# Start-up ordering on the Pool and Vector engines, warm-up transposes, the first group's token split, and the hand-off of router logits from shared feed-forward matmuls

A Trainium2 kernel in raw Bass, reviewed for correctness before it was run.

## The reference

~~~python
import numpy as np
import jax
import jax.numpy as jnp
def _softmax(x, axis=-1):
    return jax.nn.softmax(x, axis=axis)
def _gelu(x):
    return jax.nn.gelu(x, approximate=True)
def _silu(x):
    return jax.nn.silu(x)
def _sigmoid(x):
    return jax.nn.sigmoid(x)
def _layernorm(x, axis=-1, eps=1e-05):
    m = jnp.mean(x, axis=axis, keepdims=True)
    v = jnp.var(x, axis=axis, keepdims=True)
    return (x - m) / jnp.sqrt(v + eps)
def _scatter_add(tgt, idx, src, axis=0):
    return tgt.at[idx].add(src)
def _segment_sum(src, seg, n):
    return jax.ops.segment_sum(src, seg, n)
kernel_name = 'mk_flamingo_gated_d1_seqx_r8_33a254'
def setup_inputs(seed: int=0):
    np.random.seed(seed)
    _w = jnp.asarray
    def _rec_inputs():
        import jax
        import jax.numpy as jnp
        _rk = jax.random.key(seed)
        x = 0.0003765 + 1 * jax.random.normal(jax.random.fold_in(_rk, 1), (16, 128, 256), jnp.float32)
        _lenS = 128 - jax.random.randint(jax.random.fold_in(_rk, 7), (16,), 0, max(1, 128 // 4) + 1, jnp.int32)
        _lenS2 = 128 - jax.random.randint(jax.random.fold_in(_rk, 8), (16,), 0, max(1, 128 // 4) + 1, jnp.int32)
        _ctx_2048P = jax.random.normal(jax.random.fold_in(_rk, 11), (16, 16, 256), jnp.float32)
        _ctx_2048c = jax.random.dirichlet(jax.random.fold_in(_rk, 511), 0.3 * jnp.ones((16,), jnp.float32), (16, 128))
        _ctx_2048t = jnp.einsum('bsk,bkd->bsd', _ctx_2048c, _ctx_2048P)
        _ctx_2048t = _ctx_2048t * jax.lax.rsqrt(jnp.mean(jnp.square(_ctx_2048t)) + 1e-12) * 0.953939
        ctx_2048 = -0.000292821 + 1.00034 * (_ctx_2048t + 0.3 * jax.random.normal(jax.random.fold_in(_rk, 611), (16, 128, 256), jnp.float32))
        _g = jax.random.normal(jax.random.fold_in(_rk, 9001), (2, 1), jnp.float32)
        _g = jnp.sign(_g) * jnp.maximum(jnp.abs(_g), 1.0) + (_g == 0) * 1.0
        g_xattn = _g[0]
        g_ffn = _g[1]
        return (x, ctx_2048, g_xattn, g_ffn)
    x, ctx_2048, g_xattn, g_ffn = _rec_inputs()
    def _L0_xattn_setup():
        import jax, jax.numpy as jnp
        import numpy as np
        key = jax.random.key(seed)
        k1, k2, k3, k4, k5 = jax.random.split(key, 5)
        B, D_MODEL, L = (2, 128, 256)
        HEAD_DIM = 8
        H = D_MODEL // HEAD_DIM
        return {'k': jax.random.normal(k1, (B, D_MODEL, L), dtype=jnp.float32), 'v': jax.random.normal(k2, (B, D_MODEL, L), dtype=jnp.float32), 'q': jax.random.normal(k3, (B, D_MODEL, L), dtype=jnp.float32), 'ssm_kernel': jax.random.normal(k4, (H, L), dtype=jnp.float32), 'D': jax.random.normal(k5, (H,), dtype=jnp.float32), 'head_dim': HEAD_DIM}
    _L0_xattn_all = _L0_xattn_setup()
    _L0_xattn_in = {k: v for k, v in _L0_xattn_all.items() if k in ('ssm_kernel', 'D')}
    del _L0_xattn_all
    def _L0_ffn_setup():
        import jax, jax.numpy as jnp
        import numpy as np
        B, S, D = (4, 256, 256)
        E = 8
        H = 352
        CAP_F = 1.0
        def _moe(x, Wg, W1, W3, W2, sw1, sw3, sw2):
            b, sl, d = x.shape
            T = b * sl
            C = int(CAP_F * T / E)
            xt = x.reshape(T, d)
            probs = jax.nn.softmax(xt @ Wg, axis=-1)
            eidx = jnp.argmax(probs, axis=-1)
            gate = jnp.take_along_axis(probs, eidx[:, None], 1)[:, 0]
            oh = jax.nn.one_hot(eidx, E, dtype=jnp.int32)
            pos = (jnp.cumsum(oh, axis=0) * oh).sum(-1) - 1
            keep = pos < C
            flat = jnp.where(keep, eidx * C + pos, E * C)
            xd = jnp.zeros((E * C, d), x.dtype).at[flat].set(xt, mode='drop')
            xd = xd.reshape(E, C, d)
            h = jax.nn.silu(jnp.einsum('ecd,edh->ech', xd, W1)) * jnp.einsum('ecd,edh->ech', xd, W3)
            oe = jnp.einsum('ech,ehd->ecd', h, W2).reshape(E * C, d)
            out = jnp.take(oe, jnp.minimum(flat, E * C - 1), axis=0)
            out = out * (gate * keep.astype(x.dtype))[:, None]
            shared = jax.nn.silu(xt @ sw1) * (xt @ sw3) @ sw2
            return (out + shared).reshape(b, sl, d)
        key = jax.random.key(seed)
        ks = jax.random.split(key, 8)
        s = lambda fan: 1.0 / np.sqrt(fan)
        return {'x': jax.random.normal(ks[0], (B, S, D), jnp.float32), 'Wg': jax.random.normal(ks[1], (D, E), jnp.float32) * s(D), 'W1': jax.random.normal(ks[2], (E, D, H), jnp.float32) * s(D), 'W3': jax.random.normal(ks[3], (E, D, H), jnp.float32) * s(D), 'W2': jax.random.normal(ks[4], (E, H, D), jnp.float32) * s(H), 'sw1': jax.random.normal(ks[5], (D, H), jnp.float32) * s(D), 'sw3': jax.random.normal(ks[6], (D, H), jnp.float32) * s(D), 'sw2': jax.random.normal(ks[7], (H, D), jnp.float32) * s(H)}
    _L0_ffn_all = _L0_ffn_setup()
    _L0_ffn_in = {k: v for k, v in _L0_ffn_all.items() if k in ('Wg', 'W1', 'W3', 'W2', 'sw1', 'sw3', 'sw2')}
    del _L0_ffn_all
    return {'x': x, 'ctx_2048': ctx_2048, 'g_xattn': g_xattn, 'g_ffn': g_ffn, 'L0_xattn_ssm_kernel': _L0_xattn_in['ssm_kernel'], 'L0_xattn_D': _L0_xattn_in['D'], 'L0_ffn_Wg': _L0_ffn_in['Wg'], 'L0_ffn_W1': _L0_ffn_in['W1'], 'L0_ffn_W3': _L0_ffn_in['W3'], 'L0_ffn_W2': _L0_ffn_in['W2'], 'L0_ffn_sw1': _L0_ffn_in['sw1'], 'L0_ffn_sw3': _L0_ffn_in['sw3'], 'L0_ffn_sw2': _L0_ffn_in['sw2']}
def reference(x, ctx_2048, g_xattn, g_ffn, L0_xattn_ssm_kernel, L0_xattn_D, L0_ffn_Wg, L0_ffn_W1, L0_ffn_W3, L0_ffn_W2, L0_ffn_sw1, L0_ffn_sw3, L0_ffn_sw2):
    import jax
    import jax.numpy as jnp
    def _L0_xattn_ref(k, v, q, ssm_kernel, D, head_dim):
        import jax, jax.numpy as jnp
        import numpy as np
        B, HD, L = k.shape
        H = HD // head_dim
        fft_size = 2 * L
        k_ = k.reshape(B, H, head_dim, L)
        v_ = v.reshape(B, H, head_dim, L)
        q_ = q.reshape(B, H, head_dim, L)
        kv = jnp.einsum('bhil,bhjl->bijhl', k_, v_)
        kv_f = jnp.fft.rfft(kv, n=fft_size)
        kernel_f = jnp.fft.rfft(ssm_kernel, n=fft_size)
        y = jnp.fft.irfft(kv_f * kernel_f, n=fft_size)[..., :L]
        out = y + kv * D[None, None, None, :, None]
        out = jnp.einsum('bijhl,bhil->bjhl', out, q_)
        out = jnp.transpose(out, (0, 2, 1, 3)).reshape(B, H * head_dim, L)
        return out.astype(k.dtype)
    def _L0_ffn_ref(x, Wg, W1, W3, W2, sw1, sw3, sw2):
        import jax, jax.numpy as jnp
        import numpy as np
        B, S, D = (4, 256, 256)
        E = 8
        H = 352
        CAP_F = 1.0
        def _moe(x, Wg, W1, W3, W2, sw1, sw3, sw2):
            b, sl, d = x.shape
            T = b * sl
            C = int(CAP_F * T / E)
            xt = x.reshape(T, d)
            probs = jax.nn.softmax(xt @ Wg, axis=-1)
            eidx = jnp.argmax(probs, axis=-1)
            gate = jnp.take_along_axis(probs, eidx[:, None], 1)[:, 0]
            oh = jax.nn.one_hot(eidx, E, dtype=jnp.int32)
            pos = (jnp.cumsum(oh, axis=0) * oh).sum(-1) - 1
            keep = pos < C
            flat = jnp.where(keep, eidx * C + pos, E * C)
            xd = jnp.zeros((E * C, d), x.dtype).at[flat].set(xt, mode='drop')
            xd = xd.reshape(E, C, d)
            h = jax.nn.silu(jnp.einsum('ecd,edh->ech', xd, W1)) * jnp.einsum('ecd,edh->ech', xd, W3)
            oe = jnp.einsum('ech,ehd->ecd', h, W2).reshape(E * C, d)
            out = jnp.take(oe, jnp.minimum(flat, E * C - 1), axis=0)
            out = out * (gate * keep.astype(x.dtype))[:, None]
            shared = jax.nn.silu(xt @ sw1) * (xt @ sw3) @ sw2
            return (out + shared).reshape(b, sl, d)
        return _moe(x, Wg, W1, W3, W2, sw1, sw3, sw2)
    x = x + jnp.tanh(g_xattn[0]) * _L0_xattn_ref(ctx_2048, ctx_2048, _layernorm(x, axis=-1), L0_xattn_ssm_kernel, L0_xattn_D, 8)
    x = x + jnp.tanh(g_ffn[0]) * _L0_ffn_ref(_layernorm(x, axis=-1), L0_ffn_Wg, L0_ffn_W1, L0_ffn_W3, L0_ffn_W2, L0_ffn_sw1, L0_ffn_sw3, L0_ffn_sw2)
    return x
_drawn_inputs = setup_inputs
def setup_inputs(seed=0):
    import zlib
    import numpy as np
    out = dict(_drawn_inputs(seed))
    spreads = {}
    factors = {'L0_ffn_Wg': 8.0,
     'L0_ffn_W1': 8.0,
     'L0_ffn_W3': 7.643,
     'L0_ffn_W2': 7.608,
     'L0_ffn_sw1': 3.055,
     'L0_ffn_sw3': 2.849,
     'L0_ffn_sw2': 2.859}
    for name, (base, spread) in spreads.items():
        noise = np.random.default_rng([zlib.crc32(name.encode()), seed]).standard_normal(out[name].shape)
        drawn = base * np.exp(spread * noise) if base else spread * noise
        out[name] = jnp.asarray(drawn.astype(out[name].dtype))
    for name, factor in factors.items():
        out[name] = (out[name] * factor).astype(out[name].dtype)
    return out
~~~

## The kernel before

This version passed the check below.

Parts that the change does not touch are left out, as marked.

~~~python
from contextlib import ExitStack
import concourse.bass as bass
from concourse import mybir
F32 = mybir.dt.float32
F32R = mybir.dt.float32r
I32 = mybir.dt.int32
ALU = mybir.AluOpType
ACT = mybir.ActivationFunctionType
AX_X = mybir.AxisListType.X
P = 128
B, CH, L = 16, 128, 256
DH = 8
H = CH // DH
BLK = L // P
NG = 4
GB = B // NG
PL = BLK * GB
NPL = 36
KVH = NPL * PL
QPL = 12
CW = QPL * PL
E, HID, CAP = 8, 352, B * CH // 8
KPAD = L + P - 1
HC = (0, 128, HID - 128)
AGAIN = 2 * 128 - HC[2]
GUW, DW = 2 * 2 * HID, 3 * L
ROW = L + 2
HP = 3 * 128
SHW = 2 * 2 * HP
EPS = 1e-5
UNITS = H // 2
ROUNDED = (4, 5, 6, 7, 8, 10, 12, 14)
DOWN_SPLITS = [("shared", 4)] + [("expert", blk) for blk in ROUNDED if blk >= 8]
CONV = NG * UNITS
THREE_BANKS = 15
XRING, BRING = 4, 4
OUT_OF_RANGE = 4096.0
SPLIT_HIGH, SPLIT_SLOT = 9, 10
SETS = 5
SGS = 3
ROUTER_SLOT = 6
KVQ = 4 * KVH
KVRING = 5
REST_SLOT = 21
TERMS = 8
TURNS = 22
FULL_TERMS = 2
HEADS = 24
TROW = HEADS * 64
EXPERT_SPLIT_SLOT = CONV + 12
DOWN_SLOTS = {CONV + 5: 4, EXPERT_SPLIT_SLOT + 1: 8}
DOWN_LOW_SLOTS = {CONV + 5: 4, EXPERT_SPLIT_SLOT + 2: 8}
STEPS = {
    "ln1_stats": 1, "ln1_scale": 2, "ln1_apply": 2, "turn_q": 5,
    "turn_r0": 1, "turn_r1": 2, "residual0": 2, "residual1": 3, "ln2_stats": 3, "ln2_scale": 4, "ln2_apply": 5,
    "turn_xT": 6, "tokens_low": 7, "logits": 10, "exp": 10, "places": 12, "gate": 12, "scatter": 12,
}
FIRST_STEPS = {"ln2_stats": 3, "ln2_scale": 3, "ln2_apply": 4, "turn_xT": 7, "tokens_low": 8}
THIRD_STEPS = {"ln2_apply": 4, "logits": 9, "exp": 9, "places": 10, "gate": 10, "scatter": 10}
OWN_STEPS = (FIRST_STEPS, {}, THIRD_STEPS)
LAST_STEPS = {
    "turn_r0": 1, "turn_r1": 1, "residual0": 2, "residual1": 2, "ln2_stats": 2, "ln2_scale": 2, "ln2_apply": 2,
    "turn_xT": 4, "tokens_low": 5, "logits": 7, "exp": 7, "gate": 8, "places": 9, "scatter": 9,
}
SCATTER_REST = {24: 0, CONV: 1}
POOL_SUMS = [("ln1", g) for g in range(1, NG)]
PREPARING = ("ln1_stats", "ln1_scale", "ln1_apply", "turn_q")
def due(step, s):
    if step in PREPARING:
        g, late = divmod(s - STEPS[step], UNITS)
        return g + 1 if late == 0 and 0 < g + 1 < NG else -1
    if s == CONV + LAST_STEPS[step]:
        return NG - 1
    for g, own in enumerate(OWN_STEPS):
        if s == UNITS * (g + 1) + own.get(step, STEPS[step]):
            return g
    return -1
def kv_due(s):
    g, i = divmod(s, UNITS)
    return (g + 1, i // 2) if i % 2 == 0 and g + 1 < NG else (-1, 0)
def unit(s):
    g, i = divmod(s, UNITS)
# ... lines 83 to 110 left out
SHARED_AT = shared_uses()
SLOTS = max(SHARED_AT) + 1
XE_SLOT = SLOTS - 2
# ... lines 114 to 121 left out
FU = [SHARED_AT[s] for s in sorted(SHARED_AT)]
SHARED_USES = len(FU)
WIDE_USES = sum(s < CONV + 2 for s in SHARED_AT)
FU += expert_uses()
FU_AT = {use: n for n, use in enumerate(FU)}
GU_SEQ = [use for use in FU if use[0] == "gu"]
GU_NUM = {use: n for n, use in enumerate(GU_SEQ)}
SPLIT_SEQ = [use for use in GU_SEQ if use[1] in ROUNDED]
SPLIT_NUM = {use: n for n, use in enumerate(SPLIT_SEQ)}
# ... lines 131 to 146 left out
TP = transposing_uses()
TP_AT = {use: n for n, use in enumerate(TP)}
BY_ACT = {"q": True, "xT": False, "xe": False, "r": False, "logits": False, "pos": False}
def build(nc, x, ctxt, kpad, skip_d, g_x, g_f, wg, w1, w3, w2, sw1, sw3, sw2, out):
    xd = nc.dram_tensor("xd_scratch", (E * CAP, ROW), F32, kind="Internal").ap()
    kskip = nc.dram_tensor("kskip_scratch", (H, KPAD), F32, kind="Internal").ap()
    out_rows = out.rearrange("b c l -> (b c) l")
    with ExitStack() as ctx:
        def sb(name, shape, dt=F32):
            return ctx.enter_context(nc.sbuf_tensor(name, shape, dt))
        def sem(name):
            return ctx.enter_context(nc.semaphore(name))
        x_sb = sb("x_sb", [P, B, L])
        with ExitStack() as convolving:
            ct = convolving.enter_context(nc.sbuf_tensor("ct", [P, 2, H * CW], F32))
            toep = convolving.enter_context(nc.sbuf_tensor("toep", [P, H, L], F32))
# ... lines 163 to 175 left out
        with ExitStack() as early:
            qr = early.enter_context(nc.sbuf_tensor("qr", [P, 2, H * QPL * PL], F32))
# ... lines 178 to 236 left out
        z = [ctx.enter_context(nc.psum_tensor(f"z{i}", [P, 2, 512], F32)) for i in range(2)]
        fbz = ctx.enter_context(nc.psum_tensor("fbz", [P, 2, 512], F32))
        fb = [fbz[:, i, :] for i in range(2)]
        z_banks = [*z, fbz]
        tp = [ctx.enter_context(nc.psum_tensor(f"tp{i}", [P, 512], F32)) for i in range(2)]
        x_in = [sem(f"x_in{g}") for g in range(NG)]
        ctx_in = [sem(f"ctx_in{g}") for g in range(NG)]
        ctx_first = sem("ctx_first")
        toep_in = [sem(f"toep_in{k}") for k in range(4)]
        skip_in = sem("skip_in")
        x_half = sem("x_half")
        toep_first = sem("toep_first")
        d_in = sem("d_in")
        d_chosen = sem("d_chosen")
        spread = sem("spread")
        anti_turned = sem("anti_turned")
        diag_added = sem("diag_added")
        xn_dve = sem("xn_dve")
        small_in = sem("small_in")
        gates_in = sem("gates_in")
        gates_copied = sem("gates_copied")
        shared_gu_in = sem("shared_gu_in")
        shared_down_in = sem("shared_down_in")
        gu_in = [sem(f"gu_in{i}") for i in range(SETS)]
        down_in = [sem(f"down_in{i}") for i in range(SETS)]
        router_placed = sem("router_placed")
        lg_copied = sem("lg_copied")
        w_high = sem("w_high")
        w_low_dve = sem("w_low_dve")
        w_low_pool = sem("w_low_pool")
        xd_zeroed = sem("xd_zeroed")
        pool_consts = sem("pool_consts")
        dve_consts = sem("dve_consts")
        tanh_done = sem("tanh_done")
        skip_added = sem("skip_added")
        skip_stored = sem("skip_stored")
        kv_pool = sem("kv_pool")
        kv_dve = sem("kv_dve")
        kv_square = sem("kv_square")
        stats_done = sem("stats_done")
        rstd_done = sem("rstd_done")
        xn_done = sem("xn_done")
        xrow_done = sem("xrow_done")
        xrow_dve = sem("xrow_dve")
        q_done = sem("q_done")
        z_ready = sem("z_ready")
# ... lines 283 to 287 left out
        tp_free_dve = sem("tp_free_dve")
        f_ready = sem("f_ready")
        silu_done = sem("silu_done")
        x_high = sem("x_high")
        f_free = sem("f_free")
        hidden_high = sem("hidden_high")
        hidden_low = sem("hidden_low")
# ... lines 295 to 334 left out
        def rows(blk, c):
            return HID - 256 if blk >= 8 and c == 2 else P
        def hidden(blk, c):
            return hL[:, blk % 4, :] if c == 2 else hT[:, blk % 2, c, :]
        def hidden_free(eng, blk, c):
# ... lines 340 to 342 left out
            elif before >= 0:
                eng.wait_ge(f_ready, FU_AT[("y", before, 0)] + 1)
        def rounded_hidden(blk, c, low):
            return hid_tail[:, blk % 4, low, :] if c == 2 else hid_head[:, blk % 2, c, low, :]
# ... lines 347 to 355 left out
        NORM_AT = {what: n for n, what in enumerate(norms)}
# ... lines 357 to 361 left out
        def load_rows(sp, e):
# ... lines 363 to 365 left out
            if e >= XRING:
                sp.wait_ge(tp_ready, TP_AT[("xe", e - XRING, 0)] + 1)
                sp.wait_ge(tok_done, e - XRING + 1)
                sp.wait_ge(f_free, FU_AT[("y", 8 + e - XRING, 0)] + 1)
            sp.dma_start(xe[:, e % XRING, :, :],
                         xd[e * CAP:(e + 1) * CAP, :].rearrange("(t p) n -> p t n", p=P)).then_inc(xe_in[e % XRING], 16)
        def kv_planes(g, i, o, a, dims_kv, dims_ct):
            return (view(kv, (4 * g + i) % KVRING * KVQ + o, [[KVH, 4], *dims_kv]),
                    view(ct, (g % 2) * H * CW + 4 * quarter(g, i) * CW + a, [[CW, 4], *dims_ct]))
        def kv_products(eng, g, i, first, done):
            n = 4 - first
            dst, left = kv_planes(g, i, 64 * first, 0, [[64, n], [1, 64]], [[0, n], [1, 64]])
# ... lines 378 to 402 left out
        def _(sp):
            def load_ctx(g):
                if g >= 2:
                    sp.wait_ge(kv_pool, 4 * (g - 2) + 3)
                    sp.wait_ge(kv_square, 4 * (g - 2) + 3)
                    if g == 2:
                        sp.wait_ge(kv_dve, 1)
                sp.dma_start(ct[:, g % 2, :], ctxt[g]).then_inc(ctx_in[g], 16)
            def load_x(g):
# ... lines 412 to 435 left out
            def load_expert(e):
                if e == 0:
                    sp.wait_ge(tp_ready, TP_AT[("r", NG - 1, 1)] + 1)
                if e >= SETS:
                    sp.wait_ge(w_low_dve, e - SETS + 2)
                    sp.wait_ge(f_ready, FU_AT[("y", 8 + e - SETS, 0)] + 1)
                load_gu(gu_set[e % SETS], w1[e], w3[e], gu_in[e % SETS])
                load_tail(down_set[e % SETS], w2[e], down_in[e % SETS], 0)
# ... lines 444 to 467 left out
            for n in range(8):
                if n == 2:
                    for e in range(SETS):
                        load_expert(e)
                sp.wait_ge(f_free, FU_AT[("y", n, 0)] + 1)
                sp.dma_start(out[2 * n:2 * n + 2].rearrange("b c l -> c b l"),
                             x_sb[:, 2 * n:2 * n + 2, :]).then_inc(base_stored, 16)
# ... lines 475 to 484 left out
        def _(pool):
            linked = [0]
            def chain(ins):
                linked[0] += 1
                ins.then_inc(plink, 1)
                pool.wait_ge(plink, linked[0])
            def scale_and_bias(n):
                pool.wait_ge(stats_done, n + 1)
                if n >= 1:
                    norm_read(pool, n - 1)
                if norms[n] in POOL_SUMS:
                    chain(pool.tensor_scalar(veps[:, :], mv[:, :, 1], EPS, None, ALU.add))
                    pool.tensor_scalar(mneg[:, :], mv[:, :, 0], -1.0, None, ALU.mult)
                chain(pool.tensor_tensor(rstd[:, :], veps[:, :], mhalf[:, :], ALU.pow))
                pool.tensor_tensor(nbias[:, :], mneg[:, :], rstd[:, :], ALU.mult).then_inc(rstd_done, 1)
            chain(pool.memset(ident[:, :], 0.0))
            pool.affine_select(out=ident[:, :], in_=ident[:, :], compare_op=ALU.not_equal, fill=1.0, base=0,
                               pattern=[[-1, P]], channel_multiplier=1).then_inc(pool_consts, 1)
            chain(pool.memset(anti[:, :], 0.0))
            pool.affine_select(out=anti[:, :], in_=anti[:, :], compare_op=ALU.not_equal, fill=1.0, base=1 - P,
                               pattern=[[1, P]], channel_multiplier=1).then_inc(pool_consts, 1)
            chain(pool.memset(rstd[:, :], 1.0))
            chain(pool.tensor_tensor(rstd[:, :], rstd[:, :], rstd[:, :], ALU.pow))
            pool.wait_ge(dve_consts, 5)
            scale_and_bias(0)
            kv_place_free(pool, 0, 1)
            for c in range(1, 4):
                kv_products(pool, 0, c, 1, kv_pool)
            scale_and_bias(1)
            pool.affine_select(out=tri[:, :], in_=ones[:, :], compare_op=ALU.is_ge, fill=0.0, base=-1,
                               pattern=[[1, P]], channel_multiplier=-1).then_inc(pool_consts, 1)
            pool.iota(ebase[:, :, :], pattern=[[0, GB], [CAP, E]], base=0, channel_multiplier=0,
                      allow_small_or_imprecise_dtypes=True).then_inc(pool_consts, 1)
            pool.iota(prio[:, :, :], pattern=[[0, GB], [-1, E]], base=E, channel_multiplier=0,
                      allow_small_or_imprecise_dtypes=True).then_inc(pool_consts, 1)
            def fold(s):
                g, u = unit(s)
                pool.wait_ge(prods, s + 1)
                low, high = (view(terms, first_head(g, u) * 64 + i * 4 * TROW, [[TROW, 4], [1, 128]])
                             for i in range(2))
                pool.tensor_tensor(low, low, high, ALU.add).then_inc(folded, 1)
            def scatter(g, parts):
                for b in parts:
                    n = GB * g + b
                    pool.indirect_dma_start(
                        out=xd, out_offset=bass.IndirectOffsetOnAxis(ap=dest[:, n:n + 1], axis=0),
                        in_=xrow[:, g % 2, b, :], in_offset=None, bounds_check=E * CAP - 1,
                        oob_is_err=False).then_inc(scattered[g % 2], 16)
            def split_up():
                pool.wait_ge(w_high, 1)
                up = slice(2 * HP, 4 * HP)
                pool.tensor_tensor(wl_gu[0][:, up], shared_gu[:, up], plain(wh_gu[0][:, up]),
                                   ALU.subtract).then_inc(w_low_pool, 1)
            for s in range(SLOTS):
                g, i = kv_due(s)
                if g >= 0:
                    kv_place_free(pool, g, i)
                    kv_products(pool, g, i, 1, kv_pool)
                if 1 <= s <= CONV and unit(s - 1)[0] >= FULL_TERMS:
                    fold(s - 1)
                for what in ("ln1", "ln2"):
                    if due(what + "_scale", s) >= 0 and (what, due(what + "_scale", s)) != ("ln1", 1):
                        scale_and_bias(NORM_AT[(what, due(what + "_scale", s))])
                if s == SLOTS - 1:
                    pool.wait_ge(z_ready, CONV)
# ... lines 550 to 566 left out
            def gather(e):
# ... lines 568 to 571 left out
                if e >= BRING:
                    pool.wait_ge(f_free, FU_AT[("y", 8 + e - BRING, 0)] + 1)
                for t in range(2):
                    pool.indirect_dma_start(
# ... lines 576 to 579 left out
            for e in range(E):
                if e + 1 < E:
                    gather(e + 1)
                for t in range(2):
                    pool.wait_ge(f_free, FU_AT[("y", 8 + e, 0)] + 1 + (t if e == E - 1 else 0))
                    pool.indirect_dma_start(
                        out=out_rows, out_offset=bass.IndirectOffsetOnAxis(ap=tok[:, e, t:t + 1], axis=0),
# ... lines 587 to 589 left out
        def _(act):
# ... lines 591 to 626 left out
                               view(qr, o, [[QPL * PL, H], [1, 4 * PL]]), ACT.Copy).then_inc(q_done, 1)
            def xT_high(g):
                if g >= 2:
                    act.wait_ge(f_ready, gu_last(2 * (g - 2) + 1) + 1)
                for k in range(2):
                    n = TP_AT[("xT", g, k)]
                    act.wait_ge(tp_ready, n + 1)
                    act.activation(xTh[:, g % 2, k, :], tp[n % 2][:, :], ACT.Copy).then_inc(x_high, 1)
            def exponentials(g):
                act.wait_ge(shifted, g + 1)
                if g >= 1:
                    act.wait_ge(gate_done, g)
                act.activation(ex[:, :, :], sh[:, :, :], ACT.Exp).then_inc(exp_done, 1)
            def silu(n):
                kind, blk, c = FU[n]
                if kind != "gu":
                    return
                k = GU_NUM[FU[n]]
                act.wait_ge(f_ready, n + 1)
                if k >= SGS:
                    act.wait_ge(f_free, FU_AT[GU_SEQ[k - SGS]] + 1)
                bank, _ = f_bank(n)
                if blk < 8 and c == 2:
                    if blk >= 2:
                        act.wait_ge(tp_ready, TP_AT[("logits", blk // 2 - 1, 0)] + 1)
                    act.activation(lgT[:, blk % 2 * 256:(blk % 2 + 1) * 256], bank[0:E, 0:256],
                                   ACT.Copy).then_inc(lg_copied, 1)
                n = rows(blk, c)
                act.activation(sg[0:n, k % SGS, :], bank[0:n, 0:256], ACT.Silu).then_inc(silu_done, 1)
            def hidden_to_high(n):
                use = use_ahead(n)
                if use is None:
                    return
                _, blk, c = use
                act.wait_ge(f_free, FU_AT[use] + 1)
                act.wait_ge(z_ready, CONV)
                before = blk - (4 if c == 2 else 2)
                if before in ROUNDED:
                    act.wait_ge(f_ready, FU_AT[("y", before, 0)] + 1)
                k = rows(blk, c)
                act.activation(rounded_hidden(blk, c, 0)[0:k], hidden(blk, c)[0:k], ACT.Copy).then_inc(hidden_high, 1)
            def down_to_high(blk):
                w = down_number(blk)
                act.wait_ge(z_ready, CONV)
                if blk < 8:
                    act.wait_ge(shared_down_in, 32)
                else:
                    act.wait_ge(down_in[(blk - 8) % SETS], 32 * ((blk - 8) // SETS + 1))
                if w >= 2:
                    last = 7 if w == 2 else DOWN_SPLITS[w - 2][1]
                    act.wait_ge(f_ready, FU_AT[("y", last, 0)] + 1)
                act.activation(rounded_down(blk, 0), raw_down(blk), ACT.Copy).then_inc(down_high, 1)
            def xe_high(e):
                n = TP_AT[("xe", e, 0)]
                act.wait_ge(tp_ready, n + 1)
                act.wait_ge(f_ready, gu_last((5, 7)[e] if e < 2 else 8 + e - 2) + 1)
                act.activation(xTh[:, e % 2, :, 0:CAP], tp[n % 2][:, :].rearrange("p (k n) -> p k n", k=2),
                               ACT.Copy).then_inc(x_high, 1)
            def weights_high(w):
# ... lines 686 to 694 left out
                else:
                    act.wait_ge(f_ready, gu_last(8 + e - 2) + 1)
                act.activation(wh_gu[w % 2][:, 0:GUW], gu_set[e % SETS], ACT.Copy).then_inc(w_high, 1)
            act.dma_start(kp[:, :], kpad).then_inc(skip_in, 16)
            act.dma_start(dcol[:, :], bass.AP(skip_d.tensor, skip_d.offset, [[1, H], [1, 1]])).then_inc(skip_in, 16)
            act.dma_start(ct[:, 0, 0:4 * CW], ctxt[0, :, 0:4 * CW]).then_inc(ctx_first, 16)
            act.dma_start(gates[:, 0:1], bass.AP(g_x.tensor, g_x.offset, [[0, 1], [1, 1]])).then_inc(gates_in, 16)
            act.dma_start(gates[:, 1:2], bass.AP(g_f.tensor, g_f.offset, [[0, 1], [1, 1]])).then_inc(gates_in, 16)
# ... lines 703 to 711 left out
            for s in range(SLOTS):
# ... lines 713 to 718 left out
                if s in SHARED_AT:
                    hidden_to_high(FU_AT[SHARED_AT[s]])
                    silu(FU_AT[SHARED_AT[s]])
                if kv_due(s)[0] >= 0:
                    squares(*kv_due(s))
# ... lines 724 to 755 left out
        def _(dve):
# ... lines 757 to 853 left out
            def feed_forward(n):
                kind, blk, c = FU[n]
                bank, _ = f_bank(n)
                if kind == "gu":
# ... lines 858 to 861 left out
                    dve.tensor_tensor(hidden(blk, c)[0:n, :], bank[0:n, 256:512], sg[0:n, k % SGS, :],
                                      ALU.mult).then_inc(f_free, 1)
                elif blk < 8:
                    dve.wait_ge(f_ready, n + 1)
                    xb = x_sb[:, 2 * blk:2 * blk + 2, :].rearrange("p b l -> p (b l)")
                    dve.scalar_tensor_tensor(out=xb, in0=bank, scalar=tg[:, 1:2], in1=xb,
                                             op0=ALU.mult, op1=ALU.add).then_inc(f_free, 1)
                else:
                    e = blk - 8
                    dve.wait_ge(f_ready, n + 1)
                    dve.wait_ge(gathered[e % BRING], 32 * (e // BRING + 1))
                    if e >= 2:
                        dve.wait_ge(stored[e % 2], 32 * (e // 2))
                    for t in range(2):
                        last = n == len(FU) - 1
                        if last:
                            dve.wait_ge(f_ready, n + 1 + t)
                        ins = dve.scalar_tensor_tensor(
                            out=fin[:, e % 2, t, :], in0=last_bank(t)[:, 0:L] if last else bank[:, t * L:(t + 1) * L],
                            scalar=xe[:, e % XRING, t, L:L + 1], in1=bg[:, e % BRING, t, :],
                            op0=ALU.mult, op1=ALU.add)
                        if last or t == 1:
                            ins.then_inc(f_free, 1)
            def hidden_to_low(n):
                use = use_ahead(n)
# ... lines 887 to 915 left out
                v = xe[:, e % XRING, :, L + 1]
                chain(dve.tensor_scalar(tv[:, :], v, 0.0, OUT_OF_RANGE, ALU.is_equal, ALU.mult))
                ins = dve.scalar_tensor_tensor(out=tok[:, e, :], in0=tv[:, :], scalar=-1.0, in1=v,
                                               op0=ALU.add, op1=ALU.add)
                ins.then_inc(tok_done, 1)
                dve.wait_ge(tok_done, e + 1)
            dve.memset(mhalf[:, :], -0.5).then_inc(dve_consts, 1)
            dve.memset(ones[:, :], 1.0).then_inc(dve_consts, 1)
            dve.memset(zeros, 0.0).then_inc(dve_consts, 1)
            dve.memset(acc[:, 0, :], 0.0).then_inc(dve_consts, 1)
            dve.memset(shared_down[0:AGAIN, 2 * L:3 * L], 0.0).then_inc(dve_consts, 1)
            dve.memset(pads, 0.0).then_inc(dve_consts, 1)
            dve.wait_ge(dve_consts, 5)
            dve.wait_ge(skip_in, 32)
            dve.tensor_tensor(kp[:, P - 1:P], kp[:, P - 1:P], dcol[:, :], ALU.add).then_inc(skip_added, 1)
            dve.wait_ge(pool_consts, 1)
            dve.tensor_scalar(d_of[:, :], ident[0:H, 0:2], dcol[:, 0:1], None, ALU.mult).then_inc(d_chosen, 1)
            norm_stats(0)
            dve.wait_ge(ctx_first, 16)
            kv_products(dve, 0, 0, 0, kv_dve)
            dve.wait_ge(rstd_done, 1)
            for b in range(2, GB):
                ins = dve.tensor_scalar(xn[:, b, :], x_sb[:, b, :], rstd[:, b:b + 1], nbias[:, b:b + 1], ALU.mult, ALU.add)
            ins.then_inc(xn_dve, 1)
            dve.wait_ge(anti_turned, 1)
            dve.wait_ge(d_in, 1)
            dve.wait_ge(toep_first, 16)
            for h in range(2):
                dve.scalar_tensor_tensor(out=toep[:, h, 0:P], in0=fb[0][:, 0:P], scalar=d_bc[:, h:h + 1],
                                         in1=toep[:, h, 0:P], op0=ALU.mult, op1=ALU.add).then_inc(diag_added, 1)
            for s in range(SLOTS):
                for k in range(2):
                    if due(f"residual{k}", s) >= 0:
                        first_residual(due(f"residual{k}", s), k)
                    g = due("residual0", s)
                    if g in (0, NG - 1) and k == 0:
                        dve.wait_ge(rstd_done, NORM_AT[("ln2", g)])
                        for b in range(2):
                            dve.bn_stats(stats[:, b, :], x_sb[:, GB * g + b, :])
                    if due("tokens_low", s) >= 0:
                        turned_low(due("tokens_low", s), k)
                if due("ln2_stats", s) in (0, NG - 1):
                    norm_stats(NORM_AT[("ln2", due("ln2_stats", s))], 2)
                if due("gate", s) == NG - 1:
                    gate(NG - 1)
# ... lines 961 to 964 left out
                if s in SHARED_AT:
                    hidden_to_low(FU_AT[SHARED_AT[s]])
                    feed_forward(FU_AT[SHARED_AT[s]])
                if due("ln1_stats", s) >= 1:
                    dve.wait_ge(x_in[due("ln1_stats", s)], 16)
                    norm_stats(NORM_AT[("ln1", due("ln1_stats", s))])
                if due("ln2_stats", s) in (1, 2):
                    norm_stats(NORM_AT[("ln2", due("ln2_stats", s))])
                if due("logits", s) >= 0:
                    choose(due("logits", s))
                if 0 <= due("places", s) < NG - 1:
                    slot_of_token(due("places", s))
                if due("ln2_apply", s) == NG - 1:
                    last_norm()
                if 0 <= due("gate", s) < NG - 1:
# ... lines 980 to 991 left out
            for n in range(SHARED_USES, len(FU)):
                kind, blk, c = FU[n]
                hidden_to_low(n)
                feed_forward(n)
                if kind == "gu" and c == 2 and blk > 8 and blk in ROUNDED:
                    down_to_low(blk)
                if kind == "gu" and c == 0 and 10 <= blk + 1 < 16:
                    weights_low(blk + 1 - 7)
                if kind == "gu" and c == 1 and 10 <= blk + 1 < 16:
                    expert_tokens_low(blk + 1 - 8)
                    tokens_of_slots(blk + 1 - 8)
        @block.tensor
        def _(pe):
            def convolve(s):
                g, u = unit(s)
                i = s % UNITS // 2
                if g == 0 and i == 0:
                    pe.wait_ge(kv_dve, 1)
                else:
                    pe.wait_ge(kv_pool, 4 * g + i)
# ... lines 1012 to 1021 left out
                for k in range(2):
# ... lines 1023 to 1027 left out
                    mm = pe.matmul(zs[:, k, 0:KVH], toep[:, h, 0:P], view(kv, o, [[1, KVH]]),
                                   start=False, stop=True, skip_group_check=True)
                mm.then_inc(z_ready, 1)
            def turn_q(g):
                pe.wait_ge(xn_done, g + 1)
                if g == 0:
                    pe.wait_ge(xn_dve, 1)
                for k in range(BLK):
                    n = TP_AT[("q", g, k)]
                    tp_wait(pe, n)
                    for b in range(GB):
                        mm = pe.transpose(tp[n % 2][:, b * P:(b + 1) * P], xn[:, b, k * P:(k + 1) * P], ident[:, :])
                    mm.then_inc(tp_ready, 1)
            def turn_r(g, k):
                pe.wait_ge(prods, UNITS * (g + 1))
# ... lines 1043 to 1046 left out
                for j in range(2 * BLK):
                    b, blk = 2 * k + j // BLK, j % BLK
                    for t in range(terms_of(g)):
                        src = view(terms, t * TROW + first_head(g, 0) * 64 + blk * GB + b, [[PL, CH]])
                        mm = pe.matmul(tp[n % 2][:, j * P:(j + 1) * P], src, ident[:, :], is_transpose=True,
                                       start=(t == 0), stop=(t == terms_of(g) - 1))
                mm.then_inc(tp_ready, 1)
            def turn_xT(g):
                pe.wait_ge(xrow_done, g + 1)
                if g == NG - 1:
                    pe.wait_ge(xrow_dve, 1)
                for k in range(2):
                    n = TP_AT[("xT", g, k)]
                    tp_wait(pe, n)
                    for b in range(GB):
                        mm = pe.transpose(tp[n % 2][:, b * P:(b + 1) * P],
                                          xrow[:, g % 2, b, k * P:(k + 1) * P], ident[:, :])
                    mm.then_inc(tp_ready, 1)
            def wait_xT(g):
                pe.wait_ge(tp_free_dve, sum(not BY_ACT[k[0]] for k in TP[:TP_AT[("xT", g, 1)] + 1]))
            def logits(g):
# ... lines 1068 to 1070 left out
                for b in range(GB):
                    mm = pe.transpose(tp[n % 2][:, b * E:(b + 1) * E], lgT[:, b * P:(b + 1) * P], ident[0:E, 0:E])
                mm.then_inc(tp_ready, 1)
            def places(g):
                n = TP_AT[("pos", g, 0)]
# ... lines 1076 to 1084 left out
            def feed_forward(n):
# ... lines 1086 to 1089 left out
                elif before >= 0:
                    pe.wait_ge(f_free, before + 1)
                else:
                    pe.wait_ge(prods, THREE_BANKS)
                e = blk - 8
                if kind == "gu":
                    w = max(0, e + 1)
                    if c == (2 if e < 0 else 0):
                        if e < 0:
                            wait_xT(blk // 2)
                            pe.wait_ge(w_low_pool, 1)
                        else:
                            pe.wait_ge(tp_free_dve, sum(not BY_ACT[k[0]] for k in TP[:TP_AT[("xe", e, 0)] + 1]))
                        pe.wait_ge(w_low_dve, w + 1)
                    place = blk // 2 % 2 if e < 0 else e % 2
                    first = (blk % 2) * 256 if e < 0 else 0
                    for m in range(2):
                        for k in range(2):
                            col = (m * 2 + k) * (HP if e < 0 else HID) + c * P
                            for j, (wt, xt) in enumerate(((wh_gu, xTh), (wl_gu, xTh), (wh_gu, xTl))):
                                mm = pe.matmul(bank[0:rows(blk, c), m * 256:(m + 1) * 256],
                                               wt[w % 2][:, col:col + rows(blk, c)],
                                               xt[:, place, k, first:first + 256],
                                               start=(k == 0 and j == 0), stop=(k == 1 and j == 2))
                    mm.then_inc(f_ready, 1)
                elif n == len(FU) - 1:
                    pe.wait_ge(down_in[e % SETS], 32 * (e // SETS + 1))
                    pe.wait_ge(f_free, f_bank(n + 1)[1] + 1)
                    for t, c in ((0, 0), (0, 1), (1, 0), (0, 2), (1, 1), (1, 2)):
                        pe.wait_ge(f_free, FU_AT[("gu", blk, c)] + 1)
                        mm = pe.matmul(last_bank(t)[:, 0:L], hidden(blk, c)[0:rows(blk, c), t * P:(t + 1) * P],
                                       down_set[e % SETS][0:rows(blk, c), c * L:(c + 1) * L],
                                       start=(c == 0), stop=(c == 2))
                        if c == 2:
                            mm.then_inc(f_ready, 1)
                elif blk in ROUNDED:
                    halves_ready(pe, blk)
                    pe.wait_ge(down_low, down_number(blk) + 1)
                    for t in range(2):
                        for c in range(3):
                            for j, (h_low, d_low) in enumerate(((0, 0), (0, 1), (1, 0))):
                                mm = pe.matmul(bank[:, t * L:(t + 1) * L],
                                               rounded_hidden(blk, c, h_low)[0:rows(blk, c), t * P:(t + 1) * P],
                                               rounded_down(blk, d_low, c * L, L)[0:rows(blk, c), :],
                                               start=(c == 0 and j == 0), stop=(c == 2 and j == 2))
                    mm.then_inc(f_ready, 1)
                else:
                    pe.wait_ge(f_free, gu_last(blk) + 1)
                    if e < 0:
                        pe.wait_ge(shared_down_in, 32)
# ... lines 1140 to 1142 left out
                    for t in range(2):
                        for c in range(3):
                            mm = pe.matmul(bank[:, t * L:(t + 1) * L],
                                           hidden(blk, c)[0:rows(blk, c), t * P:(t + 1) * P],
                                           down[0:rows(blk, c), c * L:(c + 1) * L], start=(c == 0), stop=(c == 2))
                    mm.then_inc(f_ready, 1)
            def turn_xe(e):
                n = TP_AT[("xe", e, 0)]
                tp_wait(pe, n)
                pe.wait_ge(xe_in[e % XRING], 16 * (e // XRING + 1))
                for k in range(2):
                    for t in range(2):
                        mm = pe.transpose(tp[n % 2][:, k * CAP + t * P:k * CAP + (t + 1) * P],
                                          xe[:, e % XRING, t, k * P:(k + 1) * P], ident[:, :])
                mm.then_inc(tp_ready, 1)
            pe.wait_ge(pool_consts, 2)
            pe.transpose(fb[0][:, 0:P], anti[:, :], ident[:, :]).then_inc(anti_turned, 1)
            def turns(n):
                for _ in range(n):
                    pe.transpose(tp[1][:, 0:P], ident[:, :], ident[:, :])
            turns(TURNS)
            pe.wait_ge(dve_consts, 2)
            pe.wait_ge(d_chosen, 1)
            pe.matmul(fb[1][:, 0:2], ones[0:H, :], d_of[:, :], start=True, stop=True).then_inc(spread, 1)
            turns(TURNS)
            turn_q(0)
            convolve(0)
            pe.wait_ge(d_in, 1)
            pe.wait_ge(gates_in, 32)
            pe.matmul(fb[1][:, 2:4], ones[0:1, :], gates[:, :], start=True, stop=True).then_inc(spread, 1)
            for s in range(SLOTS):
                if 1 <= s < CONV:
                    convolve(s)
                if s in SHARED_AT:
                    feed_forward(FU_AT[SHARED_AT[s]])
                if due("logits", s) >= 0:
                    logits(due("logits", s))
                for k in range(2):
                    if due(f"turn_r{k}", s) >= 0:
                        turn_r(due(f"turn_r{k}", s), k)
                for step, work in (("turn_q", turn_q), ("turn_xT", turn_xT), ("places", places)):
                    if due(step, s) >= 0:
                        work(due(step, s))
                if s >= XE_SLOT:
                    turn_xe(s - XE_SLOT)
            for n in range(SHARED_USES, len(FU)):
                kind, blk, c = FU[n]
                feed_forward(n)
                if kind == "gu" and c == 1 and 10 <= blk + 1 < 16:
                    turn_xe(blk + 1 - 8)
def lay_out(a):
# ... lines 1194 to 1206 left out
def kernel(**inputs):
# ... lines 1208 to 1211 left out
    args = [nc.dram_tensor(name, v.shape, F32, kind="ExternalInput").ap() for name, v in arrays.items()]
    out = nc.dram_tensor("out", (B, CH, L), F32, kind="ExternalOutput").ap()
# ... lines 1214 to 1217 left out
~~~

## The change

The change shortens waits at the start of the kernel and around the first tokens. Vector normalises its half of the first group before it forms the first products, Pool builds its constants before it waits for the second group's statistics, fewer warm-up transposes run, and the first group's low token halves are taken one slot earlier. For the shared feed-forward, a new semaphore `router_ready` fires once the gate half (`m == 0`) of the `c == 2` use is complete. The Scalar engine can then copy the router logits into `lgT` while the Tensor engine computes the other half.

~~~diff
--- before.py
+++ after.py
@@ -42,9 +42,9 @@
 KVQ = 4 * KVH
 KVRING = 5
 REST_SLOT = 21
 TERMS = 8
-TURNS = 22
+TURNS, TURNS_BEHIND = 22, 13
 FULL_TERMS = 2
 HEADS = 24
 TROW = HEADS * 64
 EXPERT_SPLIT_SLOT = CONV + 12
@@ -54,9 +54,9 @@
     "ln1_stats": 1, "ln1_scale": 2, "ln1_apply": 2, "turn_q": 5,
     "turn_r0": 1, "turn_r1": 2, "residual0": 2, "residual1": 3, "ln2_stats": 3, "ln2_scale": 4, "ln2_apply": 5,
     "turn_xT": 6, "tokens_low": 7, "logits": 10, "exp": 10, "places": 12, "gate": 12, "scatter": 12,
 }
-FIRST_STEPS = {"ln2_stats": 3, "ln2_scale": 3, "ln2_apply": 4, "turn_xT": 7, "tokens_low": 8}
+FIRST_STEPS = {"ln2_stats": 3, "ln2_scale": 3, "ln2_apply": 4, "turn_xT": 7, "tokens_low": 7}
 THIRD_STEPS = {"ln2_apply": 4, "logits": 9, "exp": 9, "places": 10, "gate": 10, "scatter": 10}
 OWN_STEPS = (FIRST_STEPS, {}, THIRD_STEPS)
 LAST_STEPS = {
     "turn_r0": 1, "turn_r1": 1, "residual0": 2, "residual1": 2, "ln2_stats": 2, "ln2_scale": 2, "ln2_apply": 2,
@@ -260,8 +260,9 @@
         gu_in = [sem(f"gu_in{i}") for i in range(SETS)]
         down_in = [sem(f"down_in{i}") for i in range(SETS)]
         router_placed = sem("router_placed")
         lg_copied = sem("lg_copied")
+        router_ready = sem("router_ready")
         w_high = sem("w_high")
         w_low_dve = sem("w_low_dve")
         w_low_pool = sem("w_low_pool")
         xd_zeroed = sem("xd_zeroed")
@@ -509,15 +510,15 @@
             scale_and_bias(0)
             kv_place_free(pool, 0, 1)
             for c in range(1, 4):
                 kv_products(pool, 0, c, 1, kv_pool)
-            scale_and_bias(1)
             pool.affine_select(out=tri[:, :], in_=ones[:, :], compare_op=ALU.is_ge, fill=0.0, base=-1,
                                pattern=[[1, P]], channel_multiplier=-1).then_inc(pool_consts, 1)
             pool.iota(ebase[:, :, :], pattern=[[0, GB], [CAP, E]], base=0, channel_multiplier=0,
                       allow_small_or_imprecise_dtypes=True).then_inc(pool_consts, 1)
             pool.iota(prio[:, :, :], pattern=[[0, GB], [-1, E]], base=E, channel_multiplier=0,
                       allow_small_or_imprecise_dtypes=True).then_inc(pool_consts, 1)
+            scale_and_bias(1)
             def fold(s):
                 g, u = unit(s)
                 pool.wait_ge(prods, s + 1)
                 low, high = (view(terms, first_head(g, u) * 64 + i * 4 * TROW, [[TROW, 4], [1, 128]])
@@ -641,17 +642,18 @@
                 kind, blk, c = FU[n]
                 if kind != "gu":
                     return
                 k = GU_NUM[FU[n]]
-                act.wait_ge(f_ready, n + 1)
-                if k >= SGS:
-                    act.wait_ge(f_free, FU_AT[GU_SEQ[k - SGS]] + 1)
                 bank, _ = f_bank(n)
                 if blk < 8 and c == 2:
+                    act.wait_ge(router_ready, blk + 1)
                     if blk >= 2:
                         act.wait_ge(tp_ready, TP_AT[("logits", blk // 2 - 1, 0)] + 1)
                     act.activation(lgT[:, blk % 2 * 256:(blk % 2 + 1) * 256], bank[0:E, 0:256],
                                    ACT.Copy).then_inc(lg_copied, 1)
+                act.wait_ge(f_ready, n + 1)
+                if k >= SGS:
+                    act.wait_ge(f_free, FU_AT[GU_SEQ[k - SGS]] + 1)
                 n = rows(blk, c)
                 act.activation(sg[0:n, k % SGS, :], bank[0:n, 0:256], ACT.Silu).then_inc(silu_done, 1)
             def hidden_to_high(n):
                 use = use_ahead(n)
@@ -930,14 +932,14 @@
             dve.tensor_tensor(kp[:, P - 1:P], kp[:, P - 1:P], dcol[:, :], ALU.add).then_inc(skip_added, 1)
             dve.wait_ge(pool_consts, 1)
             dve.tensor_scalar(d_of[:, :], ident[0:H, 0:2], dcol[:, 0:1], None, ALU.mult).then_inc(d_chosen, 1)
             norm_stats(0)
-            dve.wait_ge(ctx_first, 16)
-            kv_products(dve, 0, 0, 0, kv_dve)
             dve.wait_ge(rstd_done, 1)
             for b in range(2, GB):
                 ins = dve.tensor_scalar(xn[:, b, :], x_sb[:, b, :], rstd[:, b:b + 1], nbias[:, b:b + 1], ALU.mult, ALU.add)
             ins.then_inc(xn_dve, 1)
+            dve.wait_ge(ctx_first, 16)
+            kv_products(dve, 0, 0, 0, kv_dve)
             dve.wait_ge(anti_turned, 1)
             dve.wait_ge(d_in, 1)
             dve.wait_ge(toep_first, 16)
             for h in range(2):
@@ -1110,8 +1112,10 @@
                                 mm = pe.matmul(bank[0:rows(blk, c), m * 256:(m + 1) * 256],
                                                wt[w % 2][:, col:col + rows(blk, c)],
                                                xt[:, place, k, first:first + 256],
                                                start=(k == 0 and j == 0), stop=(k == 1 and j == 2))
+                        if m == 0 and e < 0 and c == 2:
+                            mm.then_inc(router_ready, 1)
                     mm.then_inc(f_ready, 1)
                 elif n == len(FU) - 1:
                     pe.wait_ge(down_in[e % SETS], 32 * (e // SETS + 1))
                     pe.wait_ge(f_free, f_bank(n + 1)[1] + 1)
@@ -1163,9 +1167,9 @@
             turns(TURNS)
             pe.wait_ge(dve_consts, 2)
             pe.wait_ge(d_chosen, 1)
             pe.matmul(fb[1][:, 0:2], ones[0:H, :], d_of[:, :], start=True, stop=True).then_inc(spread, 1)
-            turns(TURNS)
+            turns(TURNS_BEHIND)
             turn_q(0)
             convolve(0)
             pe.wait_ge(d_in, 1)
             pe.wait_ge(gates_in, 32)
~~~

## The check

The check is the build for the chip, then a run in the instruction-level simulator with its race detector on. The run must end, and the outputs must be finite and agree with the reference within bounds. The ways it can end:

A. it passes
B. a data race: two accesses to the same memory (SBUF, PSUM or DRAM) that nothing orders, a PSUM bank conflict among them
C. a semaphore race: a wait that different increments can meet, or an increment or clear that is not ordered with a wait and can change what the wait sees
D. deadlock or hang: instructions wait on each other for ever, whether the build finds the cycle, the simulator stops, or the run times out
E. NaN or inf turns up in an output or on the way
F. wrong values: finite, but they differ from the reference by more than the check allows
G. a read of memory that was never written or still holds another tile's data, or an access out of bounds
H. the build refuses the kernel: no space, an operand or instruction that the hardware rules do not allow, or a check of the builder such as low-precision accumulation
I. the chip stops the program with an error

## The review, before the run

**Router hand-off (least trusted).** `fbz` is `[P, 2, 512]` in F32, so `fb[i]` is 512 words, exactly one 2 KiB PSUM bank. A shared `gu` use fills `bank[..., m * 256:(m + 1) * 256]` with six matmuls for `m = 0` and six for `m = 1`, so both halves share that bank.

Before the change, the copy `act.activation(lgT[...], bank[0:E, 0:256], ACT.Copy)` came after `act.wait_ge(f_ready, n + 1)`, which fires after all twelve matmuls. Now it comes after `act.wait_ge(router_ready, blk + 1)`, which fires after six. PE goes straight on to the `m = 1` matmuls, and no PE wait stands between the two halves.

The Scalar read of columns 0:256, partitions 0–7, is therefore unordered against PE writes to columns 256:512, partitions 0–127. The columns are disjoint, but the bank and quadrant 0 are the same. The Trainium skill's PSUM page says that two engines on one bank × quadrant collide even at disjoint columns, and that the guard must be by bank, not by address. The first `m = 1` matmul also has `start=True`, whose zero region is the whole bank, including the columns being read.

Six 256-column matmuls remain when the semaphore fires, so the overlap is real in time. It happens for all eight shared blocks.

The rest of the kernel keeps away from this. The last expert splits `t` over `last_bank(t)` so that Vector reads one bank while PE fills another. The gates matmul into `fb[1][:, 2:4]` comes after `pe.wait_ge(d_in, 1)`, although columns 0:2 are all that the earlier matmul wrote there.

**`router_ready` counts.** There is one increment per shared block (`e < 0 and c == 2`), eight in all, against a wait of `blk + 1`. PE is the only incrementer, so the count is sound if the blocks run in order. `lgT` reuse keeps its `tp_ready` wait on the logits transposes. Silu still waits for `f_ready` and the `sg` ring. The bank is released through `silu_done` and then `f_free`, and the copy precedes Silu on the same engine as before.

**`tokens_low` 8 → 7 for group 0.** `UNITS` is 8, so Vector now calls `turned_low(0, k)` at slot 15, the slot of `turn_xT(0)`. PE reaches that after `convolve(15)`, whose `z` bank should need products only up to slot 12, issued by Vector in earlier slots. The TP uses before it, `q(2)` at slot 13, are evacuated by ACT. Vector frees `tp` banks in the same order: residuals at 10 and 11, xT at 15, the next residual at 18. A cycle would need a shared use on PE at slot 15, before the transposes. `shared_uses` is not shown; logits at slot 18 make 16 or 17 the likely start.

**Vector prologue.** `xn` for `b` 2–3 needs `rstd_done >= 1`. Pool produces that from `stats_done` and `dve_consts`, neither of which depends on `kv_dve`. PE takes `turn_q(0)` before `convolve(0)`, which waits for `kv_dve`. There is no cycle, and `ctx_first` is still waited for before the products.

**Pool prologue.** `tri`, `ebase` and `prio` do not depend on the statistics. `pool_consts` rises in the same order. `ones` is covered by `dve_consts >= 5`. `scale_and_bias(1)` still calls `norm_read` before it overwrites `rstd` and `nbias`, and `plink` is counted in program order.

**Warm-up.** The second run of transposes drops from 22 to 13. They write only `tp[1]`, raise no semaphore and are read by nobody, so only timing changes.

**Numerics, shapes, space.** No operand, dtype or layout changes. One semaphore is added. The logits are complete after the `m = 0` stop, so the values themselves should be right; the problem is the shared bank.

Chances: A 21%, B 67%, C 2%, D 5%, E 1%, F 1%, G 1%, H 1%, I 1%.

Forecast: B

## The result

The version failed with a data race.

~~~text
PsumBankConflict: PSUM bank conflict (core 0): Activation READ(fbz) and the earlier PE WRITE(fbz) both use PSUM bank 4, partitions 0-31, and nothing orders them: the earlier instruction is PE instruction #214 and engine Activation is only synchronized with PE instructions through #208. Two engines may not access one 2048-byte PSUM bank within the same 32-partition quadrant at the same time, reads included and whether or not their bytes overlap (here partitions 0-127 on PE and 0-7 on Activation): the bank is one single-ported RAM per partition and the hardware does not arbitrate. On trn2 the NEFF runs to completion and NRT reports TRAINIUM_NC_ERROR_TYPE_PSUM_COLLISION (NRT_EXEC_COMPLETED_WITH_ERR, code 1004), a colliding read can return corrupted data and a colliding Activation or DVE write is mostly dropped; measured for every pairing of a PE write, an Activation read or write and a DVE read or write in one block, clean across quadrants and across banks. Order the two with a semaphore wait, or put them on different banks. (neuron-cc's scheduler fences such pairs, in a pass concourse does not run; Tile serializes the accesses to each PSUM bank.)
Prior Instruction I-2193 :  PE Matmult out=[dt.float32@fbz_set+256:[[1024, 128], [1, 256]]] in=[dt.float32r@xTl_set+512:[[2048, 128], [1, 256]], dt.float32r@wh_gu0_set+1408:[[1536, 128], [1, 128]]] start_tensor_calc=False stop_tensor_calc=True tile_size=(128, 128) tile_position=(0, 0)  update:S[f_ready]++1
Current Instruction I-610 : ACT Activation wait:S[router_ready]>=1 out=[dt.float32@lgT_set:[[512, 8], [1, 256]]] in=[dt.float32@fbz_set:[[1024, 8], [1, 256]], 0, 1, 0] func=ActivationFunctionType.Copy  update:S[lg_copied]++1
~~~

## The repair

A later version passed the same check. Against the failing version:

~~~diff
--- before.py
+++ after.py
@@ -255,19 +255,18 @@
         small_in = sem("small_in")
         gates_in = sem("gates_in")
         gates_copied = sem("gates_copied")
         shared_gu_in = sem("shared_gu_in")
         shared_down_in = sem("shared_down_in")
         gu_in = [sem(f"gu_in{i}") for i in range(SETS)]
         down_in = [sem(f"down_in{i}") for i in range(SETS)]
         router_placed = sem("router_placed")
         lg_copied = sem("lg_copied")
-        router_ready = sem("router_ready")
         w_high = sem("w_high")
         w_low_dve = sem("w_low_dve")
         w_low_pool = sem("w_low_pool")
         xd_zeroed = sem("xd_zeroed")
         pool_consts = sem("pool_consts")
         dve_consts = sem("dve_consts")
         tanh_done = sem("tanh_done")
         skip_added = sem("skip_added")
         skip_stored = sem("skip_stored")
@@ -637,28 +636,27 @@
                 act.wait_ge(shifted, g + 1)
                 if g >= 1:
                     act.wait_ge(gate_done, g)
                 act.activation(ex[:, :, :], sh[:, :, :], ACT.Exp).then_inc(exp_done, 1)
             def silu(n):
                 kind, blk, c = FU[n]
                 if kind != "gu":
                     return
                 k = GU_NUM[FU[n]]
+                act.wait_ge(f_ready, n + 1)
+                if k >= SGS:
+                    act.wait_ge(f_free, FU_AT[GU_SEQ[k - SGS]] + 1)
                 bank, _ = f_bank(n)
                 if blk < 8 and c == 2:
-                    act.wait_ge(router_ready, blk + 1)
                     if blk >= 2:
                         act.wait_ge(tp_ready, TP_AT[("logits", blk // 2 - 1, 0)] + 1)
                     act.activation(lgT[:, blk % 2 * 256:(blk % 2 + 1) * 256], bank[0:E, 0:256],
                                    ACT.Copy).then_inc(lg_copied, 1)
-                act.wait_ge(f_ready, n + 1)
-                if k >= SGS:
-                    act.wait_ge(f_free, FU_AT[GU_SEQ[k - SGS]] + 1)
                 n = rows(blk, c)
                 act.activation(sg[0:n, k % SGS, :], bank[0:n, 0:256], ACT.Silu).then_inc(silu_done, 1)
             def hidden_to_high(n):
                 use = use_ahead(n)
                 if use is None:
                     return
                 _, blk, c = use
                 act.wait_ge(f_free, FU_AT[use] + 1)
                 act.wait_ge(z_ready, CONV)
@@ -1107,20 +1105,18 @@
                     first = (blk % 2) * 256 if e < 0 else 0
                     for m in range(2):
                         for k in range(2):
                             col = (m * 2 + k) * (HP if e < 0 else HID) + c * P
                             for j, (wt, xt) in enumerate(((wh_gu, xTh), (wl_gu, xTh), (wh_gu, xTl))):
                                 mm = pe.matmul(bank[0:rows(blk, c), m * 256:(m + 1) * 256],
                                                wt[w % 2][:, col:col + rows(blk, c)],
                                                xt[:, place, k, first:first + 256],
                                                start=(k == 0 and j == 0), stop=(k == 1 and j == 2))
-                        if m == 0 and e < 0 and c == 2:
-                            mm.then_inc(router_ready, 1)
                     mm.then_inc(f_ready, 1)
                 elif n == len(FU) - 1:
                     pe.wait_ge(down_in[e % SETS], 32 * (e // SETS + 1))
                     pe.wait_ge(f_free, f_bank(n + 1)[1] + 1)
                     for t, c in ((0, 0), (0, 1), (1, 0), (0, 2), (1, 1), (1, 2)):
                         pe.wait_ge(f_free, FU_AT[("gu", blk, c)] + 1)
                         mm = pe.matmul(last_bank(t)[:, 0:L], hidden(blk, c)[0:rows(blk, c), t * P:(t + 1) * P],
                                        down_set[e % SETS][0:rows(blk, c), c * L:(c + 1) * L],
                                        start=(c == 0), stop=(c == 2))
~~~

## Which parts matter

Each of these was run through the same check:

- only the part of the repair at lines 646 to 648 (from `bank, _ = f_bank(n)`) of the failing version: passed the check
- only the part of the repair at lines 653 to 655 (from `act.wait_ge(f_ready, n + 1)`) of the failing version: failed with a data race, as before
- only the part of the repair at lines 1116 to 1117 (from `if m == 0 and e < 0 and c == 2:`) of the failing version: deadlocked ("DeadlockException: Deadlock detected! / simulate(): machine quiescent with 17 timeline(s) still parked — deadlock: /   core 0 I-1218: parked on SemWait { wait: SyncWait { sync_type: semaphore, id: 166, ant_name: Some("silu_done"), wait_mode: sem_ge_imm, wait_value: Some(1), wait_reg: None }, receive_overhead_ns: 7 }")

## Why

**The fault.** In a shared `gu` use, PE fills one tensor slice with both halves: `bank[0:rows(blk, c), m * 256:(m + 1) * 256]` for `m = 0` and `m = 1`. Since `fbz` is `[P, 2, 512]` in F32, `fb[i]` is exactly one 2 KiB bank.

The change raised `router_ready` after the `m = 0` half (`if m == 0 and e < 0 and c == 2:`). On ACT it moved `act.wait_ge(f_ready, n + 1)` below the logits copy. Of this use's matmuls, the copy then waited only for the `m = 0` half, through `act.wait_ge(router_ready, blk + 1)`; the `tp_ready` wait for `blk >= 2` concerns earlier transposes.

**How the message arises.** Each half is 2 × 3 = 6 matmuls. ACT is "only synchronized with PE instructions through #208", and the conflicting write is #214. The gap of six is the `m = 1` half, and #208 is then the matmul that carries `router_ready`.

The printed instructions agree:
- The weight offset 1408 equals `col` for m = 1, k = 1, c = 2: 3 × 384 + 256.
- The write has `stop_tensor_calc=True` and updates `f_ready`, so it is the last matmul of the use.
- The read waits for `router_ready` >= 1, which is `blk` 0.
- The read takes `fbz` from offset 0 and the write goes to `fbz` + 256. The bytes are disjoint, but the bank (4) and partitions 0-31 are the same.

**What removes it.** The part at lines 646 to 648 passed on its own. It puts the `f_ready` and `f_free` waits back ahead of the copy and drops the `router_ready` wait. `f_ready` is raised by the last `m = 1` matmul, so the copy follows every write of that use. This is a cure: the two accesses become ordered. It gives up the intended overlap.

The part at lines 653 to 655 only deletes the same two waits further down. Alone it leaves the copy behind `router_ready`, and the race stays. Once the first part is in, those waits are duplicates.

The part at lines 1116 to 1117 alone deletes the only increment of `router_ready` and leaves the wait. In `silu`, that wait stands before the copy, and the Silu that raises `silu_done` comes after both. PE's per-block waits under `if c == (2 if e < 0 else 0):` indicate that `c == 2` is the first use of a shared block, so ACT stops before its first Silu and `silu_done` never reaches 1. The printed I-1218, parked on `silu_done` with value 1, waits for an increment that lies behind ACT's stop. With the first part in, the increment is merely unused.

**Unrelated lines.** `TURNS_BEHIND`, the `tokens_low` step, the reordered Pool prologue and the reordered Vector prologue stay in the repaired version, which passes.

**Not settled.** The run stopped at the first conflict, so the other shared blocks were not reported, though the same code serves them. The engine of I-1218 is not shown. Putting the two halves on different banks, which the tool also offers, could keep the overlap. That is not run, and nothing shown says that a bank is free for it.

## On a chip

The fault would do harm on a chip whenever the copy and the `m = 1` matmuls overlap: the Trainium skill's PSUM page reports error 1004 for a TensorE write against a ScalarE read of one bank and quadrant, disjoint columns included, with colliding reads mostly returning wrong data. Here those reads are the router logits, so the choice of expert could change. That the overlap occurs is inferred from the six matmuls left when the semaphore fires; no chip run is shown.

## The review in hindsight

The forecast and its cause were right. The deciding step was to size the bank (512 F32 words), see that both halves lie in it, and set the guard by bank rather than by column: "The columns are disjoint, but the bank and quadrant 0 are the same." Its count of six remaining matmuls is the gap between #208 and #214.

One step is too mild. Under numerics it says "the values themselves should be right; the problem is the shared bank". The sum is indeed complete after the `m = 0` stop, but the copy's result is not safe on a chip, because a colliding read can return corrupted data. The remark about the zero region of the first `m = 1` matmul adds no danger to the data being read: such a matmul clears bits, not data.

That the copy is unordered against the `m = 1` half at all eight shared blocks follows from the code, but the run shows only `blk` 0. The `tokens_low`, Vector prologue, Pool prologue and warm-up changes, which the review cleared or left with a small doubt about deadlock, stayed unchanged in the version that passed; `router_ready`, whose counts it found sound, was removed.

## What to carry to other kernels

When a consumer is moved from a "whole tile done" semaphore to a "part done" one, list what the producer still writes after the new signal, and compare PSUM banks and 32-partition quadrants rather than columns. A finished half is not safe to read while another engine fills other columns of the same bank in the same quadrants. When an early signal is taken out again, put the old wait back ahead of the reader and remove the early wait together with its increment: removing the increment alone deadlocked here.
